# A change to a kernel

A Trainium2 kernel in raw Bass. Each change is traced through the code before it is run; then its result is given, and at the end why.

## The inputs

From the reference program:

~~~python
kernel_name = 'mk_macaron_d1_jaxref_r4_83dea8'
~~~

The reference program's inputs, by name, type and shape:

~~~text
L0_attn_x: float32 [4, 512, 512]
L0_attn_qkv_w: float32 [16, 48]
L0_attn_conv_w0: float32 [8, 1, 3, 3]
L0_attn_conv_b0: float32 [8]
L0_attn_conv_w1: float32 [8, 1, 3, 3]
L0_attn_conv_b1: float32 [8]
L0_attn_proj_w: float32 [16, 16]
L0_attn_proj_b: float32 [16]
L0_attn_ln_w: float32 [16]
L0_attn_ln_b: float32 [16]
L0_ffn_w12: float32 [8, 512, 512]
L0_ffn_w3: float32 [8, 512, 256]
L0_ffn_router_w: float32 [8, 512]
L0_ffn_expert_bias: float32 [8]
L0_ffn_sw1: float32 [2048, 512]
L0_ffn_sw2: float32 [2048, 512]
L0_ffn_sw3: float32 [512, 2048]
~~~

## The kernel

This version passes the check below. Parts that the changes do not touch are left out, as marked.

~~~python
from contextlib import ExitStack
import concourse.bass as bass
from concourse import mybir
ALU = mybir.AluOpType
ACT = mybir.ActivationFunctionType
AX = mybir.AxisListType
F32 = mybir.dt.float32
BF16 = mybir.dt.bfloat16
I32 = mybir.dt.int32
P = 128
EPS = 1e-5
class Count:
    def __init__(self, sem):
        self.sem = sem
# ... lines 15 to 28 left out
def macaron(nc, x, wall, rwT, ebias, qkvw, projw, projb, convw, convb, lnw, lnb, out):
    ROWS, D = x.shape
    NDC = D // P
    E = rwT.shape[1]
    NU = (wall.shape[0] - 1) // 2
    WW = wall.shape[2]
    HC = 256
    KT = HC // P
    NT = ROWS // P
    IMG = 512
    TI = IMG // P
    IMAGES = ROWS // IMG
    NB = (2 * ROWS + E * (P - 1)) // P
    C = qkvw.shape[0]
    H = C // 2
    WL = 8
# ... lines 45 to 49 left out
    GU = 2 * NDC * HC
    W3OFF = GU
    PASSES = ((0, 0), (0, 1), (1, 0))
    UNIT = NU * KT
    UNITS = 2 * IMAGES
    SLOTS_ALL = UNITS * UNIT
    ROUTED_AT = (UNIT + 7, 7 * UNIT + 4)
    assert W3OFF + KT * D == WW and NB == 39 and UNIT == 16 and NU == E and NT == 16
    x1p = nc.dram_tensor("x1p", [ROWS, D], F32).ap()
    x1d = nc.dram_tensor("x1d", [ROWS, D], F32).ap()
    xln2 = nc.dram_tensor("xln2", [ROWS, D], F32).ap()
# ... lines 61 to 67 stand in the diff
    ctx = ExitStack()
    with ctx:
        def sb(name, shape, dt=F32):
            return ctx.enter_context(nc.sbuf_tensor(name, shape, dt))
        banks = [ctx.enter_context(nc.psum_tensor(f"bank{i}", [P, 512], F32)) for i in range(8)]
        psG, psU, psD, psS = banks[0], banks[1], banks[2:6], banks[6:8]
# ... lines 74 to 78 left out
        rows = sb("rows", [P, 9, D])
# ... lines 80 to 83 left out
        ident = sb("ident", [P, P])
# ... lines 85 to 114 left out
        def S(name):
            if name not in sems:
                sems[name] = Count(ctx.enter_context(nc.semaphore(name)))
            return sems[name]
# ... lines 119 to 128 left out
        def words(at, n, dt=F32):
            a = region[:, at:at + n]
            return a if dt == F32 else a.bitcast(dt)
        def T(q):
            return rows[:, q, :]
# ... lines 134 to 167 left out
        def split_part(kind, n):
            cols = slice(0, GU) if kind == "gu" else slice(GU, WW)
# ... lines 170 to 174 left out
        def raw_wait(e, kind, n):
            if n >= NU:
                e.wait_ge(S(f"expert_loaded{n - NU}").sem, 16)
# ... lines 178 to 181 left out
        def act_split(e, kind, n):
            dst, cols = split_part(kind, n)
            raw_wait(e, kind, n)
            if kind == "gu" and 2 <= n < NU:
                e.wait_ge(S("h_u").sem, 2 * n - 2)
# ... lines 187 to 193 left out
            e.activation(dst[:, 0, cols], raw_of(n)[:, cols], ACT.Copy).then_inc(S("w_high").sem, 1)
        def vec_split(e, kind, n):
            dst, cols = split_part(kind, n)
            e.wait_ge(S("w_high").sem, SPLIT_NO[kind, n] + 1)
            e.tensor_tensor(dst[:, 1, cols], raw_of(n)[:, cols], dst[:, 0, cols], ALU.subtract).then_inc(S("w_low").sem, 1)
        def split_done(kind, n):
            return SPLIT_NO[kind, n] + 1
        def load_raw(e, n):
            q = n % 2
            src = wall[2 * n if n < NU else 2 * (n - NU) + 1].rearrange("p w -> p w")
            if 2 <= n < NU or n >= NU + E - 2:
                e.wait_ge(S("w_low").sem, split_done("down", n - 2 if n < NU else n - E))
            if n >= NU:
                e.dma_start(raw_of(n), src).then_inc(S(f"expert_loaded{n - NU}").sem, 16)
                return
            e.dma_start(raw[q][:, 0:GU], src[:, 0:GU]).then_inc(S(f"raw_gu_loaded{q}").sem, 16)
            e.dma_start(raw[q][:, GU:WW], src[:, GU:WW]).then_inc(S(f"raw_down_loaded{q}").sem, 16)
# ... lines 211 to 222 left out
        def load_gu(e, s):
            u, m = s // UNIT, s % UNIT // KT + 2
            w = order_of(u)[m]
            if u == 1:
                e.wait_ge(S(f"split_stored{w % 2}").sem, 16 * NU // 2)
            e.wait_ge(S("h_u").sem, s + 1)
            e.dma_start(wb[:, w % 2, :, 0:GU], wsplit[w, :, :, 0:GU]).then_inc(S(f"gu_loaded{w % 2}").sem, 16)
        def load_down(e, s):
            u, m = s // UNIT, s % UNIT // KT + 2
            w = order_of(u)[m]
            e.wait_ge(S("h_d").sem, 4 * (s + 1))
# ... lines 234 to 314 stand in the diff
                    m = e.matmul(ps[:, 0:E], self.xT32[:, c * P:(c + 1) * P], rw[:, c, :],
                                 start=(c == 0), stop=(c == NDC - 1))
                m.then_inc(S("side_made").sem, 1)
            def act_logits(self, e, ps):
                e.activation(scores[:, self.n % NT, :], ps[:, 0:E], ACT.Copy).then_inc(S("side_read").sem, 1)
# ... lines 320 to 329 left out
        EVACS = [(UNIT, 0, x, x1p, False), (ROUTED_AT[0], 1, x, x1p, False), (2 * UNIT, 1, x1p, x1d, True),
                 (3 * UNIT, 2, x1p, x1d, True), (4 * UNIT, 3, x1p, x1d, True), (5 * UNIT, 0, x2d, x2p, False),
                 (6 * UNIT, 1, x2d, x2p, False), (7 * UNIT, 2, x2d, x2p, False), (ROUTED_AT[1], 3, x2d, x2p, False),
                 (8 * UNIT, 3, None, out, False)]
# ... lines 334 to 340 stand in the diff
                self.v = v
                self.end, self.i, self.src, self.dst, self.ln = EVACS[v]
                self.k = sum(ev[4] for ev in EVACS[:v])
            def tile(self, tt):
                return T((5, 8, 2, 6)[tt] if self.v == LAST else tt)
            def rows(self, tt):
                return slice(self.i * IMG + tt * P, self.i * IMG + (tt + 1) * P)
# ... lines 348 to 358 stand in the diff
                v = self.v
                for tt in range(TI):
                    t = self.tile(tt)
                    if v == LAST:
                        e.wait_ge(S("c_sum").sem, 2 * NT - TI + tt + 1)
                    else:
                        e.wait_ge(S(f"ev_x{tt}").sem, 16 * (v + 1))
                    e.wait_ge(S("h_d").sem, 4 * (self.end - 1) + tt + 1)
                    e.scalar_tensor_tensor(out=t, in0=psD[tt][:], scalar=0.5, in1=t, op0=ALU.mult,
                                           op1=ALU.add).then_inc(S("ev").sem, 1)
                if self.ln:
                    for tt in range(TI):
                        e.wait_ge(S("ev").sem, 4 * v + tt + 1)
# ... lines 372 to 375 left out
            def vec_norm(self, e):
                for tt in range(TI):
                    e.wait_ge(S("ev_rstd").sem, 4 * self.k + tt + 1)
                    e.wait_ge(S(f"ev_stored{tt}").sem, EV_STORED[self.v] - 16)
                    e.tensor_scalar(T(tt), T(tt), mv[:, 4 + tt, 0:1], rstd[:, 4 + tt, :], ALU.subtract,
                                    ALU.mult).then_inc(S("ev_ln").sem, 1)
            def sp_store(self, e):
                for tt in range(TI):
                    e.wait_ge(S("ev").sem, 4 * self.v + tt + 1)
                    e.dma_start(self.dst[self.rows(tt), :], self.tile(tt)).then_inc(S(f"ev_stored{tt}").sem, 16)
            def sp_store_ln(self, e):
                for tt in range(TI):
                    e.wait_ge(S("ev_ln").sem, 4 * self.k + tt + 1)
                    e.dma_start(xln2[self.rows(tt), :], T(tt)).then_inc(S(f"ev_stored{tt}").sem, 16)
        def evacuated(e, v):
            for tt in range(TI):
                e.wait_ge(S(f"ev_stored{tt}").sem, EV_STORED[v])
# ... lines 393 to 401 left out
        class Combine:
# ... lines 403 to 425 left out
            def pool_gather(self, e):
                if self.m % NT == 0:
                    for k in range(NB - 2, NB):
                        e.wait_ge(S(f"y_stored{k % 2}").sem, y_stored(self.f, k))
# ... lines 430 to 434 left out
            def sp_load(self, e):
                self.free(e)
                e.dma_start(self.r, self.src[self.rows, :]).then_inc(S(f"c_x{self.q}").sem, 16)
            def sp_store(self, e):
# ... lines 439 to 441 left out
                e.dma_start(self.dst[self.rows, :], self.r).then_inc(S(f"c_out{self.q}").sem, 16)
                if self.ln:
                    e.wait_ge(S("c_ln").sem, self.m + 1)
                    e.dma_start(xln2[self.rows, :], self.a).then_inc(S(f"c_out{self.q}").sem, 16)
# ... lines 446 to 464 left out
        def gathered(f, k):
            return 16 * (f * (NB // RX) + k // RX + 1)
        def y_stored(f, k):
# ... lines 468 to 472 left out
        def pe_ranks(e, f, ps):
# ... lines 474 to 476 left out
            e.matmul(ps[:, P:P + NT * E], ones[:], msum, start=True, stop=True,
                     skip_group_check=True).then_inc(S("side_made").sem, 1)
        def act_ranks(e, f, ps):
            e.activation(ranked, ps[:, 0:2 * P], ACT.Copy).then_inc(S("side_read").sem, 1)
        def vec_list(e, o, f, k):
# ... lines 482 to 484 left out
            e.wait_ge(S("side_made").sem, piece("list", f, 0) if k else piece("ranks", f))
# ... lines 486 to 497 left out
        def pe_list(e, f, k, ps):
# ... lines 499 to 501 left out
            m.then_inc(S("side_made").sem, 1)
        def vec_idx(e, o, f):
            e.wait_ge(S("side_read").sem, piece("list", f, 1))
# ... lines 505 to 509 left out
        def route(e, o, f):
# ... lines 511 to 528 left out
            def then(ins):
# ... lines 530 to 539 stand in the diff
            for k in range(2):
# ... lines 541 to 574 left out
            e.wait_ge(S("side_read").sem, piece("ranks", f))
# ... lines 576 to 615 left out
        def bias_product(e, ps):
            e.wait_ge(c_in.sem, CONSTS)
            e.matmul(ps[0:1, 0:P], cbcol, projf, start=True, stop=True).then_inc(S("side_made").sem, 1)
# ... lines 619 to 622 left out
        def attention_constants(e, o):
# ... lines 624 to 635 left out
            e.wait_ge(S("side_read").sem, piece("bias", 0))
# ... lines 637 to 659 left out
            yield
# ... lines 661 to 667 stand in the diff
        NORM_SLOT = [b + 2 for b in B_SLOT[:-1]] + [B_SLOT[-1] + 2]
        OUT_AT = [((n + 1, 4), (n + 1, 5)) for n in NORM_SLOT]
# ... lines 670 to 686 stand in the diff
        LIST_SLOT = [s + 4 for s in ROUTE_SLOT]
        assert all(LIST_SLOT[f] + 3 < ROUTED_AT[f] for f in range(2))
        PIECES = [t[ROWS] + ("rows", n, 0) for n, t in enumerate(TILE)]
        PIECES += [t[LOGITS] + ("logits", n, 0) for n, t in enumerate(TILE)]
# ... lines 691 to 701 left out
        PIECE_NO = {p[2:]: k for k, p in enumerate(PIECES)}
        def pieces_at(s, pos):
            return [(k, p[2:]) for k, p in enumerate(PIECES) if p[:2] == (s, pos)]
        def piece(kind, n, m=0):
# ... lines 706 to 713 stand in the diff
        SHARE = {"scores": 2.5, "values": 2.6, "max": 1.5, "sums": 1.3, "merge": 2.8}
# ... lines 715 to 721 stand in the diff
        COMBINE_SLOT = [ROUTED_AT[0] + 2 * (m // 3) + m % 3 // 2 for m in range(8)]
        COMBINE_SLOT += [2 * UNIT + 3 + 2 * (m // 3) + m % 3 // 2 for m in range(8)]
        COMBINE_SLOT += [ROUTED_AT[1] + 2 * (m // 3) + m % 3 // 2 for m in range(NT)]
        WORK_SLOT = []
        for h, (d, b) in enumerate(zip(D_SLOT, B_SLOT)):
            left = [spare(h, s) for s in range(d, b)]
# ... lines 728 to 741 left out
        class Half:
# ... lines 743 to 761 left out
            def sp_load(self, e):
# ... lines 763 to 765 left out
                else:
                    e.wait_ge(S("side_made").sem, piece("out", h - 2, 1))
# ... lines 768 to 774 left out
            def sp_reload(self, e):
                e.wait_ge(S("side_made").sem, piece("qkv", min(self.h + 1, HALVES - 1), WL - 1))
# ... lines 777 to 779 left out
            def sp_store(self, e):
                e.wait_ge(S("side_read").sem, piece("out", self.h, 1))
# ... lines 782 to 784 left out
            def pe_turn(self, e, m, ps):
# ... lines 786 to 790 left out
                mm.then_inc(S("side_made").sem, 1)
            def act_turn(self, e, m, ps):
# ... lines 793 to 797 left out
                e.activation(self.tok[:, m * 512:(m + 1) * 512], ps[:], ACT.Copy).then_inc(S("side_read").sem, 1)
            def pe_qkv(self, e, g, ps):
                e.wait_ge(S("side_read").sem, piece("turn", self.h, g // 4))
                e.matmul(ps[:, 0:3 * P], self.tok[:, g * P:(g + 1) * P], wqkv[:],
                         start=True, stop=True).then_inc(S("side_made").sem, 1)
            def act_qkv(self, e, g, ps):
# ... lines 804 to 811 left out
                e.activation(third[:, :, :, g], ps[:, 5 * n:6 * n].rearrange("p (j c) -> p j c", j=WL),
                             ACT.Copy).then_inc(S("side_read").sem, 1)
# ... lines 814 to 819 left out
            def vec_work(self, e, o, kind, r, k):
                h = self.h
                two = slice(k * 2 * P // 2, (k + 1) * 2 * P // 2)
                if kind == "scores":
                    if r == 0 and k == 0:
                        e.wait_ge(S("side_read").sem, piece("qkv", h, WL - 1))
# ... lines 826 to 865 left out
            def pool_conv(self, e, o, r):
                e.wait_ge(S("t_s").sem, 2 * self.h + r + 1)
                v = self.V[r].rearrange("p (w c b) -> p w b c", w=WL, c=H)
                to = self.K[r].rearrange("p (w b c) -> p w b c", w=WL, b=WL)
# ... lines 870 to 884 left out
            def pe_back(self, e, m, ps):
# ... lines 886 to 890 left out
                mm.then_inc(S("side_made").sem, 1)
            def act_back(self, e, m, ps):
                e.activation(self.back[:, m * 512:(m + 1) * 512], ps[:], ACT.Copy).then_inc(S("side_read").sem, 1)
            def pe_proj(self, e, k, ps):
                if self.h == 0 and k == 0:
                    e.wait_ge(S("bias_moved").sem, 48)
                e.wait_ge(S("side_read").sem, piece("back", self.h, k // 2))
# ... lines 898 to 902 left out
                mm.then_inc(S("side_made").sem, 1)
            def act_proj(self, e, k, ps):
                two = ps[:].rearrange("p (t s c) -> p t s c", s=2, c=C)
                cols = slice(k * 2 * P, (k + 1) * 2 * P)
                e.activation(self.sq[:, cols].rearrange("p (t c) -> p t c", c=C), two[:, :, 0, :], ACT.Square)
                e.activation(self.dl[:, cols].rearrange("p (t c) -> p t c", c=C), two[:, :, 1, :],
                             ACT.Copy).then_inc(S("side_read").sem, 1)
# ... lines 910 to 913 left out
            def vec_spread(self, e, o):
                e.wait_ge(S("side_read").sem, piece("proj", self.h, 3))
# ... lines 916 to 932 left out
            def pe_out(self, e, m, ps):
# ... lines 934 to 938 left out
                mm.then_inc(S("side_made").sem, 1)
            def act_out(self, e, m, ps):
                dst = self.back.rearrange("p (g j) -> p j g", j=WL)[:, 4 * m:4 * m + 4, :]
                e.activation(dst, ps[:].rearrange("p (j g) -> p j g", j=4), ACT.Copy).then_inc(S("side_read").sem, 1)
        def preps(s, stage):
            return [Prep(n) for n in range(2 * NT) if TILE[n][stage] == s]
# ... lines 945 to 948 left out
        def evac_ln_at(s):
            return [Evac(v) for v, at in enumerate(EV_AT) if at + 1 == s and EVACS[v][4]]
        at = [R_QKV]
        def take(n, dt=F32):
            a = words(at[0], n, dt)
            at[0] += n
# ... lines 955 to 976 stand in the diff
                    for v in range(LAST):
                        if s == EV_LOAD[v]:
# ... lines 979 to 985 left out
                    for c in combines(s + 1):
                        if c.m % NT >= WAYS:
# ... lines 988 to 995 stand in the diff
                    if s == 2 * UNIT + 1:
                        e.wait_ge(S("x3_kept").sem, 16)
                        e.wait_ge(S("h_u").sem, 2 * UNIT)
                        e.dma_start(xT[1][:], xT3d).then_inc(S("x_moved").sem, 16)
                    if 0 <= s < UNIT and s % 2 == 0:
# ... lines 1001 to 1003 left out
                    for h in range(HALVES):
# ... lines 1005 to 1007 left out
                            Half(h).sp_reload(e)
# ... lines 1009 to 1018 stand in the diff
                    if s in ROUTED_AT:
# ... lines 1020 to 1022 left out
                evacuated(e, LAST)
                combined(e, KEPT)
            @blk.tensor
            def _(e):
# ... lines 1027 to 1041 left out
                def down(s, tt):
                    w, k = chunk(s), s % 2
                    first, last = s == 0 or s in EV_AT, s + 1 in EV_AT
                    if first and s:
                        e.wait_ge(S("ev").sem, 4 * EV_AT.index(s) + tt + 1)
                    if s in ROUTED_AT and tt >= 2:
                        e.wait_ge(S("r_yo").sem, NB * (ROUTED_AT.index(s) + 1))
# ... lines 1049 to 1061 left out
                def sides(s, pos):
                    for k, (kind, n, m) in pieces_at(s, pos):
                        ps = psS[k % 2]
                        if k >= 2:
                            e.wait_ge(S("side_read").sem, k - 1)
# ... lines 1067 to 1086 left out
                def slot(s):
                    u = s // UNIT
                    if s < 0:
                        for pos in range(6):
# ... lines 1091 to 1097 stand in the diff
                        if s < UNIT:
                            e.wait_ge(S("w_low").sem, split_done("gu", chunk(s)))
                        elif s % UNIT >= 2 * KT:
                            q, v = chunk_loaded(u, s % UNIT // KT)
# ... lines 1102 to 1122 left out
                def flush(s):
                    down_ready(s)
# ... lines 1125 to 1143 stand in the diff
                        for c in range(NDC):
# ... lines 1145 to 1151 stand in the diff
                        m.then_inc(S("r_h").sem, 1)
                    def hidden_T(k):
# ... lines 1154 to 1162 left out
                    def down_of(k):
                        e.wait_ge(S("r_hT").sem, NB * f + k + 1)
                        if k >= 2:
                            e.wait_ge(S("r_yo").sem, NB * f + k - 1)
# ... lines 1167 to 1174 left out
                    e.wait_ge(S("p_slot").sem, f + 1)
                    e.wait_ge(S("w_low").sem, len(SPLITS))
# ... lines 1177 to 1186 stand in the diff
                    hidden_T(NB - 1)
                    down_of(NB - 1)
# ... lines 1189 to 1195 left out
            def _(e):
                def load(dst, src):
                    e.dma_start(dst, src).then_inc(c_in.sem, 16)
                def const_load(k):
# ... lines 1200 to 1211 left out
                        load(projf[part, part], projw)
                    elif k == 9:
# ... lines 1214 to 1219 stand in the diff
                        e.wait_ge(S("side_made").sem, k + 1)
                        if kind == "rows":
                            Prep(n).act_rows(e, ps)
                        elif kind == "logits":
                            Prep(n).act_logits(e, ps)
                        elif kind == "ranks":
                            act_ranks(e, n, ps)
                        elif kind == "list":
                            e.activation(lists[:, m, :], ps[:, 0:2 * NB], ACT.Copy).then_inc(S("side_read").sem, 1)
                        elif kind == "bias":
                            e.activation(bprod[0:1, :], ps[0:1, 0:P], ACT.Copy).then_inc(S("side_read").sem, 1)
# ... lines 1231 to 1240 left out
                def slot(s):
# ... lines 1242 to 1252 left out
                    if s >= 0:
                        e.wait_ge(S("h_mul").sem, s + 1)
                        if s >= 2:
                            e.wait_ge(S("h_d").sem, 4 * (s - 1))
# ... lines 1257 to 1262 stand in the diff
                    if s == BIAS_SLOT + len(BIAS_STEPS):
# ... lines 1264 to 1272 left out
                    for f in range(2):
                        if s == SIGMOID_SLOT[f]:
# ... lines 1275 to 1285 stand in the diff
                            e.wait_ge(S("r_mul").sem, NB * f + k - 1)
                        e.activation(sg[k % 2], psH[k % 2][:, 0:HC], ACT.Silu).then_inc(S("r_silu").sem, 1)
# ... lines 1288 to 1290 left out
                        e.activation(hb[k % 2][:, 0, :], hf[k % 2], ACT.Copy).then_inc(S("r_hbh").sem, 1)
                    def result(k):
                        e.wait_ge(S("r_y").sem, NB * f + k + 1)
# ... lines 1294 to 1303 stand in the diff
                    result(NB - 1)
# ... lines 1305 to 1309 left out
            def _(e):
# ... lines 1311 to 1318 left out
                def other_constants():
# ... lines 1320 to 1329 left out
                    o.do(e.affine_select(out=tri[:], in_=ones[:], pattern=[[1, P]], compare_op=ALU.is_gt,
                                         fill=0.0, base=0, channel_multiplier=-1))
                    o.sync()
                    e.engine_nop().then_inc(c_zero.sem, 1)
                def gather_rows(f, k):
                    if k == 0:
# ... lines 1336 to 1342 stand in the diff
                def slot(s):
                    if s >= 0 and s not in ROUTED_AT:
                        e.wait_ge(S("h_hi").sem, s + 1)
                        e.tensor_tensor(hs[:, s % 2, 1, :], sgh[:, s % 2, :], hs[:, s % 2, 0, :],
                                        ALU.subtract).then_inc(S("h_lo").sem, 1)
# ... lines 1348 to 1379 left out
            def _(e):
                o = Own(e, own["dve"])
# ... lines 1382 to 1389 stand in the diff
                        e.tensor_tensor(sgh[:, s % 2, :], psU[:], sgh[:, s % 2, :], ALU.mult).then_inc(S("h_mul").sem, 1)
                    if s in ROUTED_AT:
                        e.wait_ge(S("h_hi").sem, s + 1)
                        e.tensor_tensor(hs[:, s % 2, 1, :], sgh[:, s % 2, :], hs[:, s % 2, 0, :],
                                        ALU.subtract).then_inc(S("h_lo").sem, 1)
                    for ev in evac_after(s):
                        ev.vec_sum(e, o)
# ... lines 1397 to 1404 stand in the diff
                        p.vec_stats(e, o)
                    for p in preps(s, NORMED):
                        if TILE[p.n][STATS] == s:
                            p.vec_norm(e)
                    for c in combines(s):
                        c.vec_sum(e, o)
# ... lines 1411 to 1416 stand in the diff
                        k = s - ROUTE_SLOT[f]
# ... lines 1418 to 1437 left out
                    for h in range(HALVES):
                        if s == NORM_SLOT[h]:
# ... lines 1440 to 1449 stand in the diff
                            e.wait_ge(S("r_hbl").sem, NB * f + k - 1)
                        e.tensor_tensor(hf[k % 2], psH[k % 2][:, HC:2 * HC], sg[k % 2], ALU.mult).then_inc(
                            S("r_mul").sem, 1)
                        e.wait_ge(S("r_hbh").sem, NB * f + k + 1)
                        e.tensor_tensor(hb[k % 2][:, 1, :], hf[k % 2], hb[k % 2][:, 0, :],
                                        ALU.subtract).then_inc(S("r_hbl").sem, 1)
                    def hidden_T(k):
                        e.wait_ge(S("r_HT").sem, NB * f + k + 1)
# ... lines 1458 to 1467 stand in the diff
                    hidden_T(NB - 1)
# ... lines 1469 to 1473 left out
def kernel(L0_attn_x, L0_attn_qkv_w, L0_attn_conv_w0, L0_attn_conv_b0, L0_attn_conv_w1, L0_attn_conv_b1, L0_attn_proj_w,
# ... lines 1475 to 1480 left out
    B, R, D = L0_attn_x.shape
    E = L0_ffn_w12.shape[0]
    NU = L0_ffn_sw1.shape[0] // 256
# ... lines 1484 to 1512 left out
~~~

## The check

Each version is built for the chip and then run in the instruction-level simulator with its race detector on. The run must end, and the outputs must be finite and agree with the reference within bounds. A version can fail by a data race, a semaphore race, a deadlock, NaN or inf, wrong values, a read of memory that it has not written, or a refusal by the build. The simulator fills memory that was never written with NaN and refuses most reads of bytes that still belong to an earlier tile. The race detector takes semaphore waits and drains, with what follows from them, as order. Queue order serves between TensorE's matmuls and transposes, except in the row-tile case below; on another engine it does not order a compute instruction's write after an earlier compute instruction's read, whatever the distance. It also counts as data races, when nothing orders them, two engines on one PSUM bank and 32-partition quadrant, reads included; two matmuls from different row tiles of one tiling mode into one bank and quadrant; and two Pool instructions in which different Q7 cores both read or both write the same 16 partitions, the cores being counted from each operand's start partition. A wait on an engine's compute instruction covers its earlier compute instructions. Most reads of SBUF or PSUM bytes last written under another tensor's name are refused, padding included.

## Change 1, to the kernel above

~~~diff
--- before.py
+++ after.py
@@ -61,7 +61,7 @@
     attd = nc.dram_tensor("attd", [ROWS, D], F32).ap()
     x2d = nc.dram_tensor("x2d", [ROWS, D], F32).ap()
     x2p = nc.dram_tensor("x2p", [ROWS, D], F32).ap()
-    xnd = nc.dram_tensor("xnd", [ROWS, D], F32).ap()
+    xnd = nc.dram_tensor("xnd", [ROWS, 2 * D], BF16).ap()
     sorted_y = nc.dram_tensor("sorted_y", [NB * P, D], F32).ap()
     xT3d = nc.dram_tensor("xT3d", [P, 2, NDC, IMG], BF16).ap()
     wsplit = nc.dram_tensor("wsplit", [NU, P, 2, WW], BF16).ap()
@@ -234,81 +234,95 @@
             e.dma_start(wb[:, w % 2, :, GU:WW], wsplit[w, :, :, GU:WW]).then_inc(S(f"down_loaded{w % 2}").sem, 16)
         def reload_after(s):
             return s >= UNIT and s % 2 == 1 and s % UNIT < UNIT - 2 * KT
-        def kept(n):
-            return 16 * (n // 2 + 1)
         def tile_slot(n):
             return TILE_SLOT[n]
         def row_of(n):
             t = n % NT
             return slice(t * P, (t + 1) * P)
+        def crossed(e, n):
+            e.wait_ge(S(f"p_xt{n % 4}").sem, 16 * (n // 4 + 1))
+        def kept(e, n):
+            e.wait_ge(S(f"p_kept{n % 4}").sem, 16 * (n // 4 + 1))
         class Prep:
             def __init__(self, n):
                 self.n, self.f, self.i, self.tt = n, n // NT, n % NT // TI, n % TI
                 self.j = n - NT
                 self.q = n % 2
-                self.xr = T(4 + self.q) if self.f else T(n % 4)
-                self.xc = T(6 + self.q)
+                self.low_rows = self.f and self.tt >= 2
+                base = 0 if self.low_rows else 4
+                self.xr = T(base + self.q) if self.f else T((0, 1, 2, 3, 6, 7)[n % 6])
+                self.xc = T(base + 2 + self.q) if self.f else self.xr
+                self.parts = T(base + self.q).bitcast(BF16)
                 self.xT32 = T(8)
                 self.to = XT[IMAGES * self.f + self.i]
                 self.cols = slice(self.tt * P, (self.tt + 1) * P)
+            def parts_free(self, e):
+                last = self.n - (4 if self.j >= 4 else 2)
+                if self.low_rows and self.j < 4:
+                    evacuated(e, 3)
+                elif last >= 0:
+                    kept(e, last)
+                    crossed(e, last)
             def sp_load(self, e):
                 n = self.n
                 if not self.f:
-                    if n >= 4:
-                        e.wait_ge(S("p_xc").sem, n - 3)
-                    e.dma_start(self.xr, x[row_of(n), :]).then_inc(S(f"x_loaded{n % 4}").sem, 16)
+                    if n >= 6:
+                        e.wait_ge(S("p_lo").sem, n - 5)
+                        e.wait_ge(S("side_made").sem, piece("rows", n - 6))
+                    e.dma_start(self.xr, x[row_of(n), :]).then_inc(S(f"x_loaded{n % 6}").sem, 16)
                     return
                 if self.tt == 0:
                     e.wait_ge(S("t_stored").sem, HALF_MOVES * (2 * self.i + 2))
-                if self.j >= 2:
-                    e.wait_ge(S(f"p_x2st{self.q}").sem, 16 * (self.j // 2))
-                e.wait_ge(S("p_xc").sem, n - 1)
-                e.dma_start(self.xr, x1d[row_of(n), :]).then_inc(S(f"p_rows{self.q}").sem, 16)
-                e.wait_ge(S("side_made").sem, piece("rows", n - 2))
-                e.wait_ge(S(f"p_kept{self.q}").sem, kept(n - 2))
-                e.dma_start(self.xc, attd[row_of(n), :]).then_inc(S(f"p_rows{self.q}").sem, 16)
+                if self.low_rows:
+                    evacuated(e, 3 + self.i)
+                self.parts_free(e)
+                e.dma_start(self.xr, x1d[row_of(n), :]).then_inc(S(f"p_rows{self.tt}").sem, 16)
+                if self.j >= 4:
+                    e.wait_ge(S("side_made").sem, piece("rows", n - 4))
+                    e.wait_ge(S("p_lo").sem, n - 3)
+                e.dma_start(self.xc, attd[row_of(n), :]).then_inc(S(f"p_rows{self.tt}").sem, 16)
             def sp_store(self, e):
                 if self.f:
                     e.wait_ge(S("p_x2").sem, self.j + 1)
-                    e.dma_start(x2d[row_of(self.n), :], self.xr).then_inc(S(f"p_x2st{self.q}").sem, 16)
-                e.wait_ge(S("p_xc").sem, self.n + 1)
-                e.dma_start(xnd[row_of(self.n), :], self.xc).then_inc(S(f"p_kept{self.q}").sem, 16)
+                    e.dma_start(x2d[row_of(self.n), :], self.xr).then_inc(S(f"p_x2st{self.tt}").sem, 16)
+            def sp_cross(self, e):
+                e.wait_ge(S("p_lo").sem, self.n + 1)
+                if self.f and self.tt == 0 and self.i < IMAGES - 1:
+                    e.wait_ge(S("h_u").sem, UNIT * (self.i + 2 + 1))
+                e.dma_start(self.to.rearrange("p a c r -> p (a c) r")[:, :, self.cols], self.parts,
+                            transpose=True).then_inc(S(f"p_xt{self.tt}").sem, 16)
+                e.dma_start(xnd[row_of(self.n), :], self.parts).then_inc(S(f"p_kept{self.tt}").sem, 16)
             def vec_stats(self, e, o):
                 n, q = self.n, self.q
                 if self.f:
-                    e.wait_ge(S(f"p_rows{q}").sem, 32 * (self.j // 2 + 1))
+                    e.wait_ge(S(f"p_rows{self.tt}").sem, 32 * (self.j // 4 + 1))
                     e.tensor_tensor(self.xr, self.xr, self.xc, ALU.add).then_inc(S("p_x2").sem, 1)
                     e.wait_ge(S("p_x2").sem, self.j + 1)
                 else:
-                    e.wait_ge(S(f"x_loaded{n % 4}").sem, 16 * (n // 4 + 1))
+                    e.wait_ge(S(f"x_loaded{n % 6}").sem, 16 * (n // 6 + 1))
                 row_stats(e, o, self.xr, q, "p_var")
             def pool_rstd(self, e):
                 pool_root(e, self.q, "p_var", "p_rstd", self.n)
             def vec_norm(self, e):
-                n = self.n
-                if not self.f and n >= 2:
-                    e.wait_ge(S("side_made").sem, piece("rows", n - 2))
-                    e.wait_ge(S(f"p_kept{self.q}").sem, kept(n - 2))
-                e.wait_ge(S("p_rstd").sem, n + 1)
+                e.wait_ge(S("p_rstd").sem, self.n + 1)
                 e.tensor_scalar(self.xc, self.xr, mv[:, self.q, 0:1], rstd[:, self.q, :], ALU.subtract,
                                 ALU.mult).then_inc(S("p_xc").sem, 1)
+            def act_high(self, e):
+                e.wait_ge(S("p_xc").sem, self.n + 1)
+                self.parts_free(e)
+                if self.f:
+                    e.wait_ge(S(f"p_x2st{self.tt}").sem, 16 * (self.j // 4 + 1))
+                e.activation(self.parts[:, 0:D], self.xc, ACT.Copy).then_inc(S("p_hi").sem, 1)
+            def vec_low(self, e):
+                e.wait_ge(S("p_hi").sem, self.n + 1)
+                e.tensor_tensor(self.parts[:, D:2 * D], self.xc, self.parts[:, 0:D], ALU.subtract).then_inc(S("p_lo").sem, 1)
             def pe_rows(self, e, ps):
                 e.wait_ge(S("p_xc").sem, self.n + 1)
                 for c in range(NDC):
                     m = e.transpose(ps[:, c * P:(c + 1) * P], self.xc[:, c * P:(c + 1) * P], ident[:])
                 m.then_inc(S("side_made").sem, 1)
             def act_rows(self, e, ps):
-                if self.n:
-                    e.wait_ge(S("p_lo").sem, self.n)
-                if self.f and self.tt == 0 and self.i < IMAGES - 1:
-                    e.wait_ge(S("h_u").sem, UNIT * (self.i + 2 + 1))
-                e.activation(self.xT32, ps[:], ACT.Copy)
-                e.activation(self.to[:, 0, :, self.cols], ps[:].rearrange("p (c r) -> p c r", c=NDC),
-                             ACT.Copy).then_inc(S("side_read").sem, 1)
-            def vec_low(self, e):
-                e.wait_ge(S("side_read").sem, piece("rows", self.n))
-                e.tensor_tensor(self.to[:, 1, :, self.cols], self.xT32.rearrange("p (c r) -> p c r", c=NDC),
-                                self.to[:, 0, :, self.cols], ALU.subtract).then_inc(S("p_lo").sem, 1)
+                e.activation(self.xT32, ps[:], ACT.Copy).then_inc(S("side_read").sem, 1)
             def pe_logits(self, e, ps):
                 e.wait_ge(S("side_read").sem, piece("rows", self.n))
                 for c in range(NDC):
@@ -334,7 +348,8 @@
         EV_AT = [ev[0] for ev in EVACS]
         EV_STORED = [16 * (v + 1 + sum(ev[4] for ev in EVACS[:v + 1])) for v in range(len(EVACS))]
         EV_LOAD = [at - 5 for at in EV_AT]
-        EV_LOAD[1], EV_LOAD[2], EV_LOAD[8] = EV_AT[1] - 4, EV_AT[2] - 2, EV_AT[8] - 3
+        EV_LOAD[0], EV_LOAD[1], EV_LOAD[2], EV_LOAD[6], EV_LOAD[8] = (
+            UNIT - 2, EV_AT[1] - 4, EV_AT[2] - 2, EV_AT[6] - 4, EV_AT[8] - 3)
         LAST = len(EVACS) - 1
         class Evac:
             def __init__(self, v):
@@ -348,11 +363,17 @@
             def sp_load(self, e):
                 v = self.v
                 if v == 0:
-                    e.wait_ge(S("p_xc").sem, NT)
+                    e.wait_ge(S("p_lo").sem, NT)
+                    e.wait_ge(S("side_made").sem, piece("rows", NT - 1))
                 elif v in (2, 3):
                     combined(e, NT // 2 * (v - 1))
                 else:
                     evacuated(e, v - 1)
+                if 4 <= v < 8:
+                    for n in range(NT + 4 * (v - 4) + 2, NT + 4 * (v - 3)):
+                        kept(e, n)
+                        crossed(e, n)
+                        e.wait_ge(S("side_made").sem, piece("rows", n))
                 for tt in range(TI):
                     e.dma_start(T(tt), self.src[self.rows(tt), :]).then_inc(S(f"ev_x{tt}").sem, 16)
             def vec_sum(self, e, o):
@@ -530,10 +551,11 @@
                 o.do(ins)
                 o.sync()
             e.wait_ge(S("p_sc").sem, f + 1)
-            for q in range(2):
-                e.wait_ge(S(f"p_kept{q}").sem, kept(16 * f + 14 + q))
+            for n in range(NT * f + 12, NT * f + NT):
+                kept(e, n)
+                crossed(e, n)
                 if f:
-                    e.wait_ge(S(f"p_x2st{q}").sem, 16 * 8)
+                    e.wait_ge(S(f"p_x2st{n % 4}").sem, 16 * IMAGES)
             yield
             then(e.tensor_tensor(sel, scores[:], over_e(eb[:]), ALU.add))
             yield
@@ -661,7 +683,7 @@
         HALF_MOVES = 16 * 8
         BIAS_SLOT, BIAS_STEPS = UNIT - 4, (5, 5, 4, 4)
         CONST_SLOT = 1
-        LOADED, STATS, NORMED, ROWS, LOGITS = range(5)
+        LOADED, STATS, NORMED, HIGH, ROWS, LOGITS = range(6)
         D_SLOT = [ROUTED_AT[0] + 6 + 35 * h // 4 for h in range(HALVES)]
         LOAD_SLOT = [ROUTED_AT[0] + 1, ROUTED_AT[0] + 5] + [d - 4 for d in D_SLOT[2:]]
         B_SLOT = D_SLOT[1:] + [D_SLOT[-1] + 8]
@@ -670,17 +692,17 @@
         TILE = []
         for n in range(NT):
             at = n - 7 if n < 4 else n - 4
-            loaded = None if n < 4 else TILE[n - 4][NORMED] + 1
-            TILE.append((loaded, at, at + 1, (at + 2, 0), (at + 2, 3 if n < 4 else 4)))
+            rows_at, logits_at = ((n // 2, 3 * (n % 2)), (n // 2, 3 * (n % 2) + 2)) if n < 4 else ((at + 2, 0), (at + 2, 4))
+            TILE.append((n - 5 if n >= 6 else None, at, at + 1, at + 2, rows_at, logits_at))
         for i in range(IMAGES):
             ready = OUT_AT[2 * i + 1][1][0] + 1
             if i < IMAGES - 1:
-                for k, at in enumerate((ready + 1, ready + 2, ready + 4, ready + 5)):
-                    TILE.append((at - 1 if k else ready, at, at + 1, (at + 2, 0), (at + 2, 4)))
+                for at in (ready + 1, ready + 2, ready + 3, ready + 4):
+                    TILE.append((at - 1, at, at + 1, at + 2, (at + 2, 0), (at + 2, 4)))
             else:
                 for at in (ready + 1, ready + 2):
-                    TILE.append((at, at, at, (at + 1, 1), (at + 1, 2)))
-                    TILE.append((at, at, at, (at + 1, 3), (at + 1, 5)))
+                    TILE.append((at - 1, at, at, at + 1, (at + 1, 1), (at + 1, 2)))
+                    TILE.append((at - 1, at, at, at + 1, (at + 1, 3), (at + 1, 5)))
         START = TILE[0][STATS]
         SIGMOID_SLOT = [TILE[NT * f + NT - 1][LOGITS][0] for f in range(2)]
         ROUTE_SLOT = [s + 1 for s in SIGMOID_SLOT]
@@ -706,8 +728,6 @@
             return PIECE_NO[kind, n, m] + 1
         def pieces_before(s):
             return sum(p[0] < s for p in PIECES)
-        def lows_at(s, early):
-            return [n for n, t in enumerate(TILE) if t[ROWS][0] == s and (t[ROWS][1] == 0) == early]
         WORKS = [("scores", 0, x) for x in range(4)] + [("max", 0, 0)] + [("scores", 1, x) for x in range(4)] + [
             ("max", 1, 0), ("sums", 0, 0)] + [("values", 0, x) for x in range(4)] + [("sums", 1, 0)] + [
             ("values", 1, x) for x in range(4)] + [("merge", 0, 0)]
@@ -715,7 +735,7 @@
         PE_SHARE = {"rows": 0.7, "logits": 0.6, "turn": 0.7, "qkv": 0.65, "back": 0.7, "proj": 1.2, "out": 0.7}
         def spare(h, s):
             left = 7.5 - 0.8 + sum(PE_SHARE.get(p[2], 1.0) for p in PIECES if p[0] == s)
-            left -= sum(2.2 * (t[STATS] == s) + 0.6 * (t[NORMED] == s) + 0.7 * (t[ROWS][0] == s) for t in TILE)
+            left -= sum(2.2 * (t[STATS] == s) + 0.6 * (t[NORMED] == s) + 0.7 * (t[HIGH] == s) for t in TILE)
             left -= 7.0 * (s in NORM_SLOT) + 2.8 * (s in EV_AT)
             left -= sum((1.5 + 2.0 * (m < TI)) * (at == s) for m, at in enumerate(COMBINE_SLOT))
             return max(left, 0.5)
@@ -955,22 +975,19 @@
             assert at[0] <= R_SMALL
             return a
         RX = 3
-        xs = [take(D) for _ in range(RX)]
-        xsT = [take(D, BF16).rearrange("p (a n) -> p a n", a=2) for _ in range(2)]
+        xs = [take(D, BF16) for _ in range(RX)]
+        xsT = [take(D, BF16) for _ in range(RX)]
         sg = [take(HC) for _ in range(2)]
         hf = [take(HC) for _ in range(2)]
         hb = [take(HC, BF16).rearrange("p (a n) -> p a n", a=2) for _ in range(2)]
         hT = [take(HC, BF16).rearrange("p (a k n) -> p a k n", a=2, k=KT) for _ in range(2)]
         yo = [take(D) for _ in range(2)]
-        psH, psX, psHT, psY = banks[0:2], banks[6], banks[7][:].bitcast(BF16)[:, 0:2 * HC], banks[4:6]
+        psH, psHT, psY = banks[0:2], banks[7][:].bitcast(BF16)[:, 0:2 * HC], banks[4:6]
         with nc.Block() as blk:
             @blk.sync
             def _(e):
-                for n in range(4):
+                for n in range(6):
                     Prep(n).sp_load(e)
-                load_raw(e, 0)
-                load_raw(e, 1)
-                load_raw(e, NU)
                 def slot(s):
                     for p in preps(s, LOADED):
                         p.sp_load(e)
@@ -988,8 +1005,13 @@
                             c.sp_load(e)
                     for p in preps(s, NORMED):
                         p.sp_store(e)
+                    for p in preps(s, HIGH):
+                        p.sp_cross(e)
+                    if s == -1:
+                        load_raw(e, NU)
                     if s == UNIT:
-                        e.wait_ge(S("p_lo").sem, NT)
+                        for n in range(NT - 4, NT):
+                            crossed(e, n)
                         e.wait_ge(S("h_u").sem, UNIT)
                         e.dma_start(xT[0][:], wide(0)).then_inc(S("x_moved").sem, 16)
                         e.dma_start(xT3d, wide(WIDE)).then_inc(S("x3_kept").sem, 16)
@@ -1009,10 +1031,24 @@
                         if s == OUT_AT[h][1][0]:
                             Half(h).sp_store(e)
                 def routed(f):
+                    def rows_T(k):
+                        e.wait_ge(S(f"rows_gathered{k % RX}").sem, gathered(f, k))
+                        if k >= RX:
+                            e.wait_ge(S("r_h").sem, NB * f + k - RX + 1)
+                        e.dma_start(xsT[k % RX].rearrange("p (c n) -> p c n", c=2 * NDC), xs[k % RX],
+                                    transpose=True).then_inc(S(f"r_T{k % RX}").sem, 16)
+                    def store(k):
+                        e.wait_ge(S("r_yo").sem, NB * f + k + 1)
+                        e.dma_start(sorted_y[k * P:(k + 1) * P, :], yo[k % 2]).then_inc(S(f"y_stored{k % 2}").sem, 16)
+                    for k in range(RX):
+                        rows_T(k)
                     Evac(8 if f else 1).sp_store(e)
                     for k in range(NB):
-                        e.wait_ge(S("r_yo").sem, NB * f + k + 1)
-                        e.dma_start(sorted_y[k * P:(k + 1) * P, :], yo[k % 2]).then_inc(S(f"y_stored{k % 2}").sem, 16)
+                        if k + RX < NB:
+                            rows_T(k + RX)
+                        if k:
+                            store(k - 1)
+                    store(NB - 1)
                     for m in range(WAYS):
                         Combine(NT * f + m).sp_load(e)
                 for s in range(START, SLOTS_ALL):
@@ -1091,7 +1127,8 @@
                             sides(s, pos)
                         return
                     if s % UNIT == 0:
-                        e.wait_ge(S("p_lo").sem, 4 * (u + 1))
+                        for n in range(4 * u, 4 * u + 4):
+                            crossed(e, n)
                         if u in (2, 3):
                             e.wait_ge(S("x_moved").sem, 16 * (u - 1))
                     if s % 2 == 0:
@@ -1125,19 +1162,11 @@
                     for tt in range(TI):
                         down(s, tt)
                 def routed(f):
-                    def rows_T(k):
-                        q = k % RX
-                        e.wait_ge(S(f"rows_gathered{q}").sem, gathered(f, k))
-                        if k >= 1:
-                            e.wait_ge(S("r_lo").sem, NB * f + k)
-                        for c in range(NDC):
-                            m = e.transpose(psX[:, c * P:(c + 1) * P], xs[q][:, c * P:(c + 1) * P], ident[:])
-                        m.then_inc(S("r_T").sem, 1)
                     def words_of(k, wp, at):
                         return wr[:, bass.ds(expert[k], 1), wp, at:at + D].rearrange("p o w -> p (o w)")
                     def up(k, between):
                         expert[k] = e.value_load(bexp[0:1, f, k:k + 1], min_val=0, max_val=E - 1)
-                        e.wait_ge(S("r_lo").sem, NB * f + k + 1)
+                        e.wait_ge(S(f"r_T{k % RX}").sem, gathered(f, k))
                         if k >= 2:
                             e.wait_ge(S("r_mul").sem, NB * f + k - 1)
                         n = 0
@@ -1145,7 +1174,7 @@
                             if c == NDC // 2:
                                 between()
                             for wp, xp in PASSES:
-                                m = e.matmul(psH[k % 2][:], xsT[k % 2][:, xp, c * P:(c + 1) * P],
+                                m = e.matmul(psH[k % 2][:], xsT[k % RX][:, xp * D + c * P:xp * D + (c + 1) * P],
                                              words_of(k, wp, c * D), start=(n == 0),
                                              stop=(n == 3 * NDC - 1))
                                 n += 1
@@ -1177,10 +1206,7 @@
                     e.wait_ge(S("side_read").sem, pieces_before(ROUTED_AT[f]))
                     e.wait_ge(S("h_mul").sem, ROUTED_AT[f])
                     e.wait_ge(S("ev").sem, 4 * (8 if f else 1) + 4)
-                    rows_T(0)
                     for k in range(NB):
-                        if k + 1 < NB:
-                            rows_T(k + 1)
                         up(k, lambda: hidden_T(k - 1) if k else None)
                         if k:
                             down_of(k - 1)
@@ -1214,6 +1240,9 @@
                         load(pbf[0:1, :], projb)
                         load(cbcol, convb)
                 e.dma_start(rw[:], rwT.rearrange("(c p) e -> p c e", p=P)).then_inc(S("router_loaded").sem, 16)
+                e.wait_ge(S("x_loaded0").sem, 16)
+                load_raw(e, 0)
+                load_raw(e, 1)
                 def sides(s, pos):
                     for k, (kind, n, m) in pieces_at(s, pos):
                         ps = psS[k % 2]
@@ -1257,6 +1286,8 @@
                         e.activation(hs[:, s % 2, 0, :], sgh[:, s % 2, :], ACT.Copy).then_inc(S("h_hi").sem, 1)
                         if reload_after(s):
                             load_gu(e, s)
+                    for p in preps(s, HIGH):
+                        p.act_high(e)
                     for kind, n in splits_at(s):
                         act_split(e, kind, n)
                     const_load(s - CONST_SLOT)
@@ -1275,11 +1306,6 @@
                             e.wait_ge(S("side_read").sem, piece("logits", NT * (f + 1) - 1))
                             e.activation(scores[:], scores[:], ACT.Sigmoid).then_inc(S("p_sc").sem, 1)
                 def routed(f):
-                    def rows_hi(k):
-                        e.wait_ge(S("r_T").sem, NB * f + k + 1)
-                        if k >= 2:
-                            e.wait_ge(S("r_h").sem, NB * f + k - 1)
-                        e.activation(xsT[k % 2][:, 0, :], psX[:], ACT.Copy).then_inc(S("r_hi").sem, 1)
                     def hidden(k):
                         e.wait_ge(S("r_h").sem, NB * f + k + 1)
                         if k >= 2:
@@ -1294,10 +1320,7 @@
                         if k >= 2:
                             e.wait_ge(S(f"y_stored{k % 2}").sem, y_stored(f, k - 2))
                         e.activation(yo[k % 2], psY[k % 2][:], ACT.Copy).then_inc(S("r_yo").sem, 1)
-                    rows_hi(0)
                     for k in range(NB):
-                        if k + 1 < NB:
-                            rows_hi(k + 1)
                         hidden(k)
                         if k:
                             result(k - 1)
@@ -1336,7 +1359,7 @@
                         e.wait_ge(S("idx_ready").sem, f + 1)
                         e.wait_ge(S("w_low").sem, len(SPLITS))
                     if k >= RX:
-                        e.wait_ge(S("r_T").sem, NB * f + k - RX + 1)
+                        e.wait_ge(S(f"r_T{k % RX}").sem, gathered(f, k - RX))
                     e.indirect_dma_start(out=xs[k % RX], out_offset=None, in_=xnd,
                                          in_offset=bass.IndirectOffsetOnAxis(ap=idxs[:, k:k + 1], axis=0)
                                          ).then_inc(S(f"rows_gathered{k % RX}").sem, 16)
@@ -1382,8 +1405,9 @@
                 e.wait_ge(S("ident_ready").sem, 1)
                 routing = [None, None]
                 def slot(s):
-                    for n in lows_at(s, True):
-                        Prep(n).vec_low(e)
+                    if s < 0:
+                        for p in preps(s, HIGH):
+                            p.vec_low(e)
                     if s >= 0:
                         e.wait_ge(S("h_silu").sem, s + 1)
                         e.wait_ge(S("h_u").sem, s + 1)
@@ -1397,8 +1421,6 @@
                     for p in preps(s, NORMED):
                         if TILE[p.n][STATS] < s:
                             p.vec_norm(e)
-                    for n in lows_at(s, False):
-                        Prep(n).vec_low(e)
                     for ev in evac_ln_at(s):
                         ev.vec_norm(e)
                     for p in preps(s, STATS):
@@ -1411,6 +1433,9 @@
                     for c in combines(s):
                         if c.ln:
                             c.vec_norm(e)
+                    if s >= 0:
+                        for p in preps(s, HIGH):
+                            p.vec_low(e)
                     for kind, n in splits_at(s):
                         vec_split(e, kind, n)
                     for f in range(2):
@@ -1440,10 +1465,6 @@
                             Half(h).vec_finish(e, o)
                 def routed(f):
                     Evac(8 if f else 1).vec_sum(e, o)
-                    def rows_lo(k):
-                        e.wait_ge(S("r_hi").sem, NB * f + k + 1)
-                        e.tensor_tensor(xsT[k % 2][:, 1, :], psX[:], xsT[k % 2][:, 0, :],
-                                        ALU.subtract).then_inc(S("r_lo").sem, 1)
                     def hidden(k):
                         e.wait_ge(S("r_silu").sem, NB * f + k + 1)
                         if k >= 2:
@@ -1458,10 +1479,7 @@
                         if k >= 2:
                             e.wait_ge(S("r_y").sem, NB * f + k - 1)
                         e.tensor_copy(hT[k % 2].rearrange("p a k n -> p (a k n)"), psHT).then_inc(S("r_hT").sem, 1)
-                    rows_lo(0)
                     for k in range(NB):
-                        if k + 1 < NB:
-                            rows_lo(k + 1)
                         if k:
                             hidden_T(k - 1)
                         hidden(k)
~~~

### Trace

1. The hunks in order.
   - `xnd` becomes [ROWS, 2D] BF16.
   - `Prep` gets new row slots, a `parts` buffer, `parts_free`, `sp_cross`, `act_high` and a moved `vec_low`. Its semaphores become `p_xt`, `p_kept`, `p_rows`, `p_x2st` by `tt`, and `x_loaded` by n%6.
   - `EV_LOAD[0]` and `EV_LOAD[6]` change, and `Evac.sp_load` gains waits.
   - `route` waits on four tiles' semaphores.
   - `TILE` gains HIGH. `lows_at` goes. `spare` changes.
   - `xs` and `xsT` become three BF16 buffers each, and `psX` goes.
   - SP gets six first loads, `sp_cross`, the expert load at -1, and `rows_T` by DMA transpose.
   - PE waits on `crossed` and `r_T{k%3}`, and loses its `rows_T` transposes.
   - ACT takes `load_raw` 0 and 1 plus `act_high`, and loses `rows_hi`.
   - The Pool gather waits on `r_T{k%3}`.
   - DVE moves `vec_low` and loses `rows_lo`.

2. Shapes. D is 512, since `ps[:]` of 512 columns fills `xT32`. `T(q).bitcast(BF16)` is [128, 1024], high half 0:512 and low half 512:1024. The transpose destination `p (a c) r` is [128, 8, 128], so chunk a*4+c holds columns of that chunk. PE reads `xp * D + c * P`, the same order. Dtype is 2 bytes, the issuer is SP, the destination is SBUF, and partitions are a multiple of 16, as the Trainium skill's DMA page asks. A gathered row of `xnd` has 1024 BF16 elements, and `take(D, BF16)` gives 512 words, which is 1024 elements.

3. Do two transposing streams meet? Both `sp_cross` and `rows_T` are issued from SP, and the printed gather has no transpose. The DMA page makes trouble only of different streams, so this closes.

4. First-half tiles. n=0..5 use T0,1,2,3,6,7, and n=6 reuses T0. Its load waits `p_lo >= 1` and rows piece 0. `p_lo` implies `p_hi`, hence norm and the ACT read, while the piece covers PE. Load n=6 stands in slot 1. Rows 0 is at (0,0), and the high part of n=0 is at slot -5. n=15 has norm 12, high 13, rows (13,0), and Evac 0 loads T0..3 in slot 14 after `p_lo >= 16` and rows 15. No reader is left over.

5. `parts` is T4+q. n=2 waits kept(0) and crossed(0), n=15 waits for 13. Could tiles 0 and 4 share `p_xt0` in flight? `act_high(2)` has seen crossed(0) before `p_hi` of 4, and `sp_cross(4)` follows `p_lo >= 5`, so no. For n=16, tile 12 was seen at n=14. For n=18 and 19, tiles 14 and 15 were seen at 16 and 17. From j=4 on, n-4 is waited for directly.

6. `xT32` lost its `p_lo` wait. Its readers now are only the PE logits. Pieces 0 to 3 run rows (0,0), logits (0,2), rows (0,3), logits (0,5). ACT waits `side_made >= k+1` before rows n, which covers logits n-1. The last image has positions 1,2,3,5 in the same alternation.

7. Second-half slots. D_SLOT is 29,37,46,55,64,72,81,90; NORM is 39,48,57,66,74,83,92,100; `ready` is 50,68,85,102.
   - Image 0: loads 50..53, highs 53..56. T0..3 are used by n=18,19 after `evacuated(3)`, evacuation 3 being at 48. Evac 4 loads at 59 and waits for kept, crossed and rows of 18,19.
   - Image 1: highs 71..74, Evac 5 loads at 75 on 22,23.
   - Image 2: highs 88..91, Evac 6 loads at 92. The old 91 would stand before the slot's cross, which the shifted constant avoids.
   - Image 3: loads 102,102,103,103, highs 104,105, Evac 7 loads at 107.

   SP never waits for something it issues later.

8. Does `act_high` overwrite `xr` too early? It waits `p_x2st{tt} >= 16*(j//4+1)` and `p_xc`. The x2d store and the norm read are done. Evac loads of x2d inherit this, because SP waited `p_lo` in `sp_cross`. `p_rows{tt}` gets two DMAs per tile and is awaited at 32 per round, the full amount. The `xc` load for j<4 reuses T6,T7, of the first-half tiles last read by n=10,11: Evac 0's rows-15 wait and `p_lo` close those reads. Combines in those rows lie behind `combined(e, 16)` in Evac 3 on SP.

9. XT is now written by DMA. For image 0 SP waits `h_u >= 48`, the end of unit 2. Image 1 waits 64, which also implies that PE saw `x_moved` 32. Image 2 waits 80. Image 3 has no wait, yet `p_lo` at slot 104 follows DVE's `h_u >= 105`. PE waits for four crossings per unit: u=0 needs 16 on each, u=4 needs 80, u=7 needs 128. At slot UNIT, SP waits 64 on each before moving the wide tiles.

10. A within-slot cycle? From slot 0 on, DVE waits for `p_hi` after the slot's `h_mul` product and combines. ACT reaches `act_high` after `h_mul` of this slot, which DVE gives early. DVE's splits come after `vec_low`, and ACT's splits after `act_high`. SP waits `p_lo` before half loads, whose LOAD_SLOT is four slots ahead of `D_SLOT`. Pieces in the high slots, such as the back piece at 55 or 72, follow work ending before b. The out pieces come one slot after NORM. The exact positions of some are left out.

11. Routed loop. SP issues `rows_T(0..2)`. At k=0 it issues `rows_T(3)` after `r_h >= 1`, so `xsT[0]` is free. At k=35 it issues 38 after `r_h >= 36`. Gather 3 waits `r_T0 >= 16`; f=1 counts continue from 13*16, since 39/3=13. Store k-1 waits `r_yo`. ACT's `result(k)` needs store k-2, which needs ACT's own earlier `result(k-2)` and, through `rows_T(k+2)` ahead of it on SP, gather k+2 and up(k-1) done, the latter already passed in `hidden(k)`. No cycle.

12. Who guards the first write of `xsT`? The gather waits `idx_ready` and, as printed, `w_low` of all splits. `idx_ready` follows the list pieces, thus earlier side pieces of PE and ACT. For f=1 SP has itself awaited `t_stored`. The regions' full map and `R_SMALL` are left out. The take grows by one D, 2 KiB per partition, and cannot be summed.

13. DRAM `xnd`: `route` waits kept for 12..15, reaching all tiles since each semaphore is cumulative. The second half's stores come after SP saw all gathers of f=0 in `rows_T`.

14. Early raw loads on ACT wait `x_loaded0 >= 16`. The second increment needs `p_lo`, which needs ACT past this point, so only one increment can meet it. Load 2 on SP waits `w_low`, so `raw_gu_loaded` stays ordered.

15. No fault was met. The riskiest access is SP's transpose into `xsT` over shared region words, closed by `rows_gathered` with `idx_ready` and `w_low` behind it. The remainder of doubt is the unseen region size and map. The forecast is a pass.

Verdict before the run: it passes the check (chance of passing: 75 in 100).

### Result

The version passed the check. It also gave the right result on a Trainium2 chip.

## Why change 1 passed

A near version deadlocked:

~~~text
DeadlockException: Deadlock detected!
simulate(): machine quiescent with 18 timeline(s) still parked — deadlock:
  core 0 I-10465: parked on SemWait { wait: SyncWait { sync_type: semaphore, id: 117, ant_name: Some("p_xt3"), wait_mode: sem_ge_imm, wait_value: Some(112), wait_reg: None }, receive_overhead_ns: 12 }
  core 0 I-18059: parked on SemWait { wait: SyncWait { sync_type: semaphore, id: 183, ant_name: Some("h_g"), wait_mode: sem_ge_imm, wait_value: Some(97), wait_reg: None }, receive_overhead_ns: 8 }
[cut]
~~~

From that version to this one:

~~~diff
--- before.py
+++ after.py
@@ -349,5 +349,6 @@
         EV_STORED = [16 * (v + 1 + sum(ev[4] for ev in EVACS[:v + 1])) for v in range(len(EVACS))]
         EV_LOAD = [at - 5 for at in EV_AT]
-        EV_LOAD[0], EV_LOAD[1], EV_LOAD[2], EV_LOAD[8] = UNIT - 2, EV_AT[1] - 4, EV_AT[2] - 2, EV_AT[8] - 3
+        EV_LOAD[0], EV_LOAD[1], EV_LOAD[2], EV_LOAD[6], EV_LOAD[8] = (
+            UNIT - 2, EV_AT[1] - 4, EV_AT[2] - 2, EV_AT[6] - 4, EV_AT[8] - 3)
         LAST = len(EVACS) - 1
         class Evac:
~~~

The tightest place is on the sync queue. `Evac.sp_load` now waits, for `4 <= v < 8`, on `crossed(e, n)` for the last two tiles of an image. For v=6 those are n=26 and 27, and `crossed` of 27 asks `p_xt3` for 16*(27//4+1) = 112. The only DMA that brings it there is tile 27's `sp_cross`, issued later on the same queue.

Image 2 has `ready` 85, so its tiles have `at` 86 to 89 and HIGH slots 88 to 91. `EV_AT[6]` is 96, so the default `at - 5` gives 91, the slot of tile 27's crossing. In a slot's code the `EV_LOAD` loads stand before the `sp_cross` loop, so SP would wait for a DMA behind it. The passing line `EV_AT[6] - 4` gives 92, one slot after the crossing.

The near version's only difference is that entry, and its message shows `p_xt3` parked at 112. That fits PE's wait at the start of unit 6; SP meets `kept(e, n)` of tile 27 first, and that DMA too is issued only in tile 27's `sp_cross`. Which engine I-10465 belongs to is not printed, but the cause is likely the same. The lines that wait on `h_g` are left out; if it counts one per slot, as `h_u` does, the wait for 97 belongs to slot 96, held up behind it.

The rule comes from the code: a queue blocked in a wait cannot issue what follows it.

The trace in hindsight. The forecast was right. Step 7 decided it: it placed image 2's highs at 88 to 91 and noted that "The old 91 would stand before the slot's cross", which is exactly the near version's deadlock, and it checked the other images too. Step 8 is false in "The xc load for j<4 reuses T6,T7": that holds for j=0 and 1 only. For j=2 and 3 `low_rows` gives T2 and T3, guarded by `evacuated(e, 3)`. Step 10 is loose in "LOAD_SLOT is four slots ahead": against `D_SLOT` that holds from the third half on, while the first two loads, at 24 and 28, are five and nine slots ahead of 29 and 37. Steps 10 and 12 rested on left-out lines (piece positions, region map and `R_SMALL`); the pass shows that the build accepted the space and that the run ended. Step 3 judged the transposes from the printed lines alone; the matching result on the chip showed no corruption in that run.

To carry over. When a load gains a wait on a DMA that the same queue issues later in its slot order, compute the slot of each such pair, image by image, and require the load's slot to come after the DMA's.
